# Pacing of the goods loads on the sync queue, and the corner-weight layout on GpSimd spread over the main loop

A Trainium2 kernel in raw Bass, reviewed for correctness before it was run.

## The reference

~~~python
import numpy as np
import jax
import jax.numpy as jnp
def _softmax(x, axis=-1):
    return jax.nn.softmax(x, axis=axis)
def _gelu(x):
    return jax.nn.gelu(x, approximate=True)
def _silu(x):
    return jax.nn.silu(x)
def _sigmoid(x):
    return jax.nn.sigmoid(x)
def _layernorm(x, axis=-1, eps=1e-05):
    m = jnp.mean(x, axis=axis, keepdims=True)
    v = jnp.var(x, axis=axis, keepdims=True)
    return (x - m) / jnp.sqrt(v + eps)
def _scatter_add(tgt, idx, src, axis=0):
    return tgt.at[idx].add(src)
def _segment_sum(src, seg, n):
    return jax.ops.segment_sum(src, seg, n)
kernel_name = 'mk_rec_standalone_d1_rec_r8_9c35a6'
def setup_inputs(seed: int=0):
    np.random.seed(seed)
    _w = jnp.asarray
    def _rec_inputs():
        import jax
        import jax.numpy as jnp
        _rk = jax.random.key(seed)
        r_goods = -6.35064e-05 + 0.99983 * jax.random.normal(jax.random.fold_in(_rk, 1), (2048, 200, 32), jnp.float32)
        r_candidate_ad = -0.00499425 + 1.0058 * jax.random.normal(jax.random.fold_in(_rk, 2), (2048, 32), jnp.float32)
        return (r_goods, r_candidate_ad)
    r_goods, r_candidate_ad = _rec_inputs()
    def _L0_rec_setup():
        import jax, jax.numpy as jnp
        import numpy as np
        B, N, K = (1024, 200, 32)
        HID = 36
        IN_DIM = K * (K + 2)
        key = jax.random.key(seed)
        ks = jax.random.split(key, 4)
        candidate_ad = jax.random.normal(ks[0], (B, K), dtype=jnp.float32)
        goods = jax.random.normal(ks[1], (B, N, K), dtype=jnp.float32)
        W1 = jax.random.normal(ks[2], (IN_DIM, HID), dtype=jnp.float32) * (1.0 / np.sqrt(IN_DIM))
        b1 = jnp.zeros((HID,), dtype=jnp.float32)
        W2 = jax.random.normal(ks[3], (HID, 1), dtype=jnp.float32) * (1.0 / np.sqrt(HID))
        b2 = jnp.zeros((1,), dtype=jnp.float32)
        return {'candidate_ad': candidate_ad, 'goods': goods, 'W1': W1, 'b1': b1, 'W2': W2, 'b2': b2}
    _L0_rec_all = _L0_rec_setup()
    _L0_rec_in = {k: v for k, v in _L0_rec_all.items() if k in ('W1', 'b1', 'W2', 'b2')}
    del _L0_rec_all
    return {'r_goods': r_goods, 'r_candidate_ad': r_candidate_ad, 'L0_rec_W1': _L0_rec_in['W1'], 'L0_rec_b1': _L0_rec_in['b1'], 'L0_rec_W2': _L0_rec_in['W2'], 'L0_rec_b2': _L0_rec_in['b2']}
def reference(r_goods, r_candidate_ad, L0_rec_W1, L0_rec_b1, L0_rec_W2, L0_rec_b2):
    import jax
    import jax.numpy as jnp
    def _L0_rec_ref(candidate_ad, goods, W1, b1, W2, b2):
        import jax, jax.numpy as jnp
        import numpy as np
        B, N, K = (1024, 200, 32)
        HID = 36
        IN_DIM = K * (K + 2)
        Bs, Ns, Ks = goods.shape
        outer = jnp.einsum('bi,bnj->bnij', candidate_ad, goods).reshape(Bs, Ns, Ks * Ks)
        k_b = jnp.broadcast_to(candidate_ad[:, None, :], (Bs, Ns, Ks))
        h1 = jnp.concatenate((k_b, goods, outer), axis=-1)
        act = jax.nn.sigmoid(h1 @ W1 + b1)
        weight = act @ W2 + b2
        out = jnp.sum(goods * weight, axis=1)
        return out
    y = _L0_rec_ref(r_candidate_ad, r_goods, L0_rec_W1, L0_rec_b1, L0_rec_W2, L0_rec_b2)
    return y
_drawn_inputs = setup_inputs
def setup_inputs(seed=0):
    import zlib
    import numpy as np
    out = dict(_drawn_inputs(seed))
    spreads = {'L0_rec_b1': (0.0, 0.352)}
    factors = {}
    for name, (base, spread) in spreads.items():
        noise = np.random.default_rng([zlib.crc32(name.encode()), seed]).standard_normal(out[name].shape)
        drawn = base * np.exp(spread * noise) if base else spread * noise
        out[name] = jnp.asarray(drawn.astype(out[name].dtype))
    for name, factor in factors.items():
        out[name] = (out[name] * factor).astype(out[name].dtype)
    return out
~~~

## The kernel before

This version passed the check below.

~~~python
from contextlib import ExitStack
import concourse.bass as bass
from concourse import mybir
F32 = mybir.dt.float32
BF16 = mybir.dt.bfloat16
ALU = mybir.AluOpType
ACT = mybir.ActivationFunctionType
P = 128
B, N, K, H = 2048, 200, 32, 36
HM = 32
HX = H - HM
UNITS = B // 4
PAIR_U = 8
PAIRS = UNITS // PAIR_U
G_SLOTS = 7
A_SLOTS = 3
LAG = 3
T_MAIN = HM // 4
BANK = 512
STORE = 16
WX_CHUNK = 8
WX_AHEAD = 2
RUN = 16
POOLED_ORDER = (0, 4, 2, 6)
C_W1G = 0
C_W1C = C_W1G + H
C_W1X = C_W1C + HM
C_B1M = C_W1X + 64
C_B1X = C_B1M + 1
C_W2M = C_B1X + 1
C_W2X = C_W2M + 64
C_B2 = C_W2X + 128
C_M1 = C_B2 + 1
C_M2 = C_M1 + 1
C_ALL = C_M2 + 1
def build(nc, goods_t, cand_r, cand_u, w1_outer, small, pick, out_t):
    with ExitStack() as ctx:
        def sb(name, shape, dt=F32):
            return ctx.enter_context(nc.sbuf_tensor(name, shape, dt))
        def ps(name, shape):
            return ctx.enter_context(nc.psum_tensor(name, shape, F32))
        def sem(name):
            return ctx.enter_context(nc.semaphore(name))
        goods = sb("goods", [P, G_SLOTS, PAIR_U, N])
        wm = sb("wm", [P, UNITS // RUN, HM, RUN])
        wxd = sb("wxd", [P, UNITS // 2, 2, HX])
        warm = sb("warm", [P, 1])
        wx = sb("wx", [P, UNITS // 2, 3, 16])
        act = sb("act", [P, A_SLOTS, 4, 2 * N])
        actx = sb("actx", [P, A_SLOTS, N])
        consts = sb("consts", [P, C_ALL])
        pick_sb = sb("pick_sb", [P, 4, P], BF16)
        bias = sb("bias", [P, 4, PAIRS, 2])
        biasx = sb("biasx", [P, PAIRS])
        whole = sb("whole", [P, 2, N])
        rest = sb("rest", [P, N])
        top = sb("top", [P, N], BF16)
        mid = sb("mid", [P, N], BF16)
        stack = sb("stack", [P, 2, N], BF16)
        out_stage = sb("out_stage", [P, UNITS])
        early = act[:, :, :, :].rearrange("p a r n -> p (a r n)")
        cand = early[:, 0:4 * UNITS].rearrange("p (r u) -> p r u", r=4)
        candu = early[:, 4 * UNITS:5 * UNITS]
        w1 = early[:, 5 * UNITS:5 * UNITS + (T_MAIN + 1) * K].rearrange("p (t j) -> p t j", j=K)
        w1g = consts[:, C_W1G:C_W1C]
        w1c = consts[:, C_W1C:C_W1X]
        w1x = consts[:, C_W1X:C_B1M].rearrange("p (s m) -> p s m", s=2)
        b1m = consts[:, C_B1M:C_B1X]
        b1x = consts[:, C_B1X:C_W2M]
        w2m = consts[:, C_W2M:C_W2X].rearrange("p (e m) -> p e m", e=2)
        w2x = consts[:, C_W2X:C_B2].rearrange("p (t m) -> p t m", t=4)
        b2 = consts[:, C_B2:C_M1]
        m1 = consts[:, C_M1:C_M2]
        m2 = consts[:, C_M2:C_ALL]
        z_ps = ps("z_ps", [P, 4, BANK])
        x_ps = ps("x_ps", [P, BANK])
        w_ps = ps("w_ps", [P, BANK])
        s_ps = [ps(f"s_ps{i}", [P, BANK]) for i in range(2)]
        def wb_bank(i, x):
            return z_ps[:, x, :] if i % 2 == 0 else (x_ps, w_ps, s_ps[0], s_ps[1])[x][:, :]
        def z_bank(p, r):
            return z_ps[:, r, :] if r < 3 else (z_ps[:, 3, :], s_ps[0][:, :])[p % 2]
        def s_bank(q, f, s):
            if f == 0:
                return (x_ps, s_ps[1])[s]
            if s == 1:
                return w_ps
            return z_ps[:, 0, :] if q + LAG > PAIRS else s_ps[1]
        STEPS = [T_MAIN] + list(range(T_MAIN))
        def wxd_units(x):
            return wxd[:, :, :, x].rearrange("j (p c) s -> j p s c", c=4)
        def wb_units(x):
            return wb_bank(0, x).rearrange("j (p s c) -> j p s c", s=2, c=4)
        def wm_units(h):
            return wm[:, :, h, :]
        def wb_runs(i, x):
            return wb_bank(i, x).rearrange("j (a b) -> j a b", b=RUN)
        consts_loaded = sem("consts_loaded")
        cand_loaded = sem("cand_loaded")
        candu_loaded = sem("candu_loaded")
        w1_loaded = sem("w1_loaded")
        pick_loaded = sem("pick_loaded")
        goods_loaded = [sem(f"goods_loaded{i}") for i in range(G_SLOTS)]
        out_stored = sem("out_stored")
        warm_set = sem("warm_set")
        wx_step = sem("wx_step")
        wb_made = sem("wb_made")
        wb_kept = [sem("wb_kept_act"), sem("wb_kept_dve")]
        bias_made = sem("bias_made")
        bias_kept = sem("bias_kept")
        z_done = sem("z_done")
        x_done = sem("x_done")
        act_done = sem("act_done")
        actx_done = sem("actx_done")
        w_done = sem("w_done")
        w_kept = sem("w_kept")
        part_step = sem("part_step")
        s_done = sem("s_done")
        pooled = sem("pooled")
        block = ctx.enter_context(nc.Block())
        def kept(i, x):
            return 2 * i + x // 2 + 1
        KEPT_ALL = 2 * (T_MAIN + 1)
        def laid_out(k):
            return 1 + 4 * (k + 1)
        @block.sync
        def _(sp):
            sp.dma_start(cand[:, :, :], cand_r[:, :, :]).then_inc(cand_loaded, 16)
            sp.dma_start(candu[:, :], cand_u[:, :]).then_inc(candu_loaded, 16)
            sp.wait_ge(w1_loaded, 16)
            sp.wait_ge(consts_loaded, 16)
            for p in range(PAIRS):
                for j, v in enumerate(POOLED_ORDER):
                    if p >= G_SLOTS:
                        sp.wait_ge(pooled, 4 * (p - G_SLOTS) + j + 1)
                    first = N * (PAIR_U * p + v)
                    sp.dma_start(goods[:, p % G_SLOTS, v:v + 2, :].rearrange("p u n -> p (u n)"),
                                 goods_t[:, first:first + 2 * N]).then_inc(goods_loaded[p % G_SLOTS], 16)
                q = p - G_SLOTS
                if q >= 0 and q % STORE == STORE - 1:
                    first = PAIR_U * (q + 1 - STORE)
                    sp.dma_start(out_t[:, first:first + PAIR_U * STORE],
                                 out_stage[:, first:first + PAIR_U * STORE]).then_inc(out_stored, 16)
            sp.wait_ge(pooled, 4 * PAIRS)
            first = PAIR_U * (PAIRS - STORE)
            sp.dma_start(out_t[:, first:], out_stage[:, first:]).then_inc(out_stored, 16)
            sp.wait_ge(out_stored, 16 * (PAIRS // STORE))
        @block.gpsimd
        def _(pool):
            nc.gpsimd.memset(wx[:, :, :, :], 0.0).then_inc(wx_step, 1)
            def lay_out(k):
                of = slice(4 * WX_CHUNK * k, 4 * WX_CHUNK * (k + 1))
                for r in range(4):
                    rows = slice(32 * r, 32 * r + 32)
                    nc.gpsimd.tensor_copy(wx[rows, of, 0::2, HX * r:HX * r + HX], wxd[rows, of, :, :]).then_inc(wx_step, 1)
                    pool.wait_ge(wx_step, 4 * k + r + 2)
            pool.wait_ge(wx_step, 1)
            pool.wait_ge(wb_kept[0], kept(0, 2))
            pool.wait_ge(wb_kept[1], kept(0, 3))
            for k in range(WX_AHEAD):
                lay_out(k)
            pool.wait_ge(consts_loaded, 16)
            for q in range(PAIRS):
                pool.wait_ge(w_kept, q + 1)
                nc.gpsimd.tensor_scalar(top[:, :], whole[:, q % 2, :], m1, None, ALU.mult).then_inc(part_step, 1)
                pool.wait_ge(part_step, 4 * q + 1)
                nc.gpsimd.tensor_tensor(rest[:, :], whole[:, q % 2, :], top[:, :], ALU.subtract).then_inc(part_step, 1)
                pool.wait_ge(part_step, 4 * q + 2)
                nc.gpsimd.tensor_scalar(mid[:, :], rest[:, :], m2, None, ALU.mult).then_inc(part_step, 1)
                pool.wait_ge(part_step, 4 * q + 3)
                if q >= 2:
                    pool.wait_ge(s_done, 2 * (q - 1))
                nc.gpsimd.tensor_tensor(stack[:, q % 2, :], rest[:, :], mid[:, :], ALU.subtract).then_inc(part_step, 1)
                k = q // WX_CHUNK + WX_AHEAD
                if q % WX_CHUNK == 0 and k < PAIRS // WX_CHUNK:
                    pool.wait_ge(part_step, 4 * q + 4)
                    lay_out(k)
        @block.tensor
        def _(pe):
            pe.wait_ge(w1_loaded, 16)
            pe.wait_ge(cand_loaded, 16)
            def step(i):
                for x in range(4):
                    if i == 1 and x < 2:
                        pe.wait_ge(bias_kept, x + 1)
                    if i >= 2:
                        pe.wait_ge(wb_kept[x % 2], kept(i - 2, x))
                    for c in range(4):
                        last = nc.tensor.matmul(wb_bank(i, x)[32 * c:32 * c + 32, :],
                                                w1[32 * x:32 * x + 32, STEPS[i], :],
                                                cand[32 * x:32 * x + 32, c, :], start=True, stop=True)
                    last.then_inc(wb_made, 1)
            step(0)
            pe.wait_ge(consts_loaded, 16)
            for c in range(4):
                src = cand[0:K, :, :].rearrange("i r (p s c) -> i c r p s", s=2, c=4)
                last = nc.tensor.matmul(x_ps[32 * c:32 * c + 32, :], w1c[0:K, :], src[:, c],
                                        start=True, stop=True)
            last.then_inc(bias_made, 1)
            pe.wait_ge(candu_loaded, 16)
            for s in range(2):
                for c in range(4):
                    src = candu[:, :].rearrange("i (p s c) -> i s c p", s=2, c=4)
                    last = nc.tensor.matmul(w_ps[32 * c:32 * c + 32, 0:PAIRS], w1x[:, s, :], src[:, s, c],
                                            start=s == 0, stop=s == 1)
            last.then_inc(bias_made, 1)
            for i in range(1, T_MAIN + 1):
                step(i)
            pe.wait_ge(wb_kept[0], KEPT_ALL)
            pe.wait_ge(wb_kept[1], KEPT_ALL)
            def products(p):
                pe.wait_ge(goods_loaded[p % G_SLOTS], 64 * (p // G_SLOTS + 1))
                for s in range(2):
                    for r in range(4):
                        if s == 0 and p >= 1 and r < 3:
                            pe.wait_ge(act_done, 4 * (p - 1) + r + 1)
                        for c in range(4):
                            u = PAIR_U * p + 4 * s + c
                            last = nc.tensor.matmul(z_bank(p, r)[32 * c:32 * c + 32, N * s:N * s + N],
                                                    wm[32 * r:32 * r + 32, u // RUN, :, u % RUN],
                                                    goods[32 * r:32 * r + 32, p % G_SLOTS, 4 * s + c, :],
                                                    start=True, stop=True)
                        if s == 1:
                            last.then_inc(z_done, 1)
            def products_x(p, s):
                if s == 0:
                    if p % WX_CHUNK == 0:
                        pe.wait_ge(wx_step, laid_out(p // WX_CHUNK))
                    if p >= 1:
                        pe.wait_ge(actx_done, p)
                    if p >= LAG:
                        pe.wait_ge(pooled, 4 * (p - LAG) + 1)
                for c in range(4):
                    left = wx[:, 4 * p + c, s:s + 2, :].rearrange("p b m -> p (b m)")
                    last = nc.tensor.matmul(x_ps[32 * c:32 * c + 32, 0:N], left,
                                            goods[:, p % G_SLOTS, 4 * s + c, :], start=s == 0, stop=s == 1)
                if s == 1:
                    last.then_inc(x_done, 1)
            def row_sums(p, step):
                if step == 0:
                    if p >= 1:
                        pe.wait_ge(w_kept, p)
                    if p >= LAG:
                        pe.wait_ge(pooled, 4 * (p - LAG + 1))
                    pe.wait_ge(act_done, 4 * p + 4)
                if step == 2:
                    pe.wait_ge(actx_done, p + 1)
                for t in range(4):
                    if step < 2:
                        first = N * (t // 2)
                        left, right = w2m[:, step, :], act[:, p % A_SLOTS, 2 * (t % 2) + step, first:first + N]
                    else:
                        left, right = w2x[:, t, :], actx[:, p % A_SLOTS, :]
                    last = nc.tensor.matmul(w_ps[32 * t:32 * t + 32, 0:N], left, right,
                                            start=step == 0, stop=step == 2)
                if step == 2:
                    last.then_inc(w_done, 1)
            def spread(q, f):
                if q == 0 and f == 0:
                    pe.wait_ge(pick_loaded, 16)
                if f == 0:
                    pe.wait_ge(part_step, 4 * q + 4)
                p = q + LAG
                if f == 0:
                    pe.wait_ge(actx_done, min(p, PAIRS))
                    if q >= 1:
                        pe.wait_ge(pooled, 4 * q - 1)
                else:
                    pe.wait_ge(w_kept, min(p, PAIRS))
                    pe.wait_ge(pooled, 4 * q + 2 if p <= PAIRS else 4 * q)
                for i in range(2):
                    for s in range(2):
                        rows = slice(64 * s, 64 * s + 64)
                        last = nc.tensor.matmul(s_bank(q, f, s)[:, N * i:N * i + N], pick_sb[rows, 2 * f + i, :],
                                                stack[rows, q % 2, :], start=True, stop=True)
                last.then_inc(s_done, 1)
            for p in range(PAIRS + LAG):
                q = p - LAG
                if p < PAIRS:
                    products(p)
                if p == PAIRS:
                    for step in range(3):
                        row_sums(p - 1, step)
                if q >= 0:
                    spread(q, 0)
                if 1 <= p < PAIRS:
                    for step in range(3):
                        row_sums(p - 1, step)
                if p < PAIRS:
                    products_x(p, 0)
                    products_x(p, 1)
                if q >= 0:
                    spread(q, 1)
        @block.scalar
        def _(sc):
            sc.dma_start(w1[:, :, :], w1_outer[:, :, :]).then_inc(w1_loaded, 16)
            sc.dma_start(consts[:, :], small[:, :]).then_inc(consts_loaded, 16)
            sc.dma_start(pick_sb[:, :, :], pick[:, :, :]).then_inc(pick_loaded, 16)
            sc.wait_ge(warm_set, 1)
            nc.scalar.activation(warm[:, :], warm[:, :], ACT.Sigmoid)
            sc.wait_ge(consts_loaded, 16)
            for i, t in enumerate(STEPS):
                for x in (0, 2):
                    sc.wait_ge(wb_made, 4 * i + x + 1)
                    h = 4 * t + x
                    out, src = (wxd_units(x), wb_units(x)) if i == 0 else (wm_units(h), wb_runs(i, x))
                    nc.scalar.activation(out, src, ACT.Identity, bias=w1g[:, h:h + 1]).then_inc(wb_kept[0], 1)
            sc.wait_ge(bias_kept, 2)
            for p in range(PAIRS):
                if p >= A_SLOTS:
                    sc.wait_ge(w_done, p - A_SLOTS + 1)
                for r in range(4):
                    sc.wait_ge(z_done, 4 * p + r + 1)
                    for s in range(2):
                        last = nc.scalar.activation(act[:, p % A_SLOTS, r, N * s:N * s + N],
                                                    z_bank(p, r)[:, N * s:N * s + N], ACT.Sigmoid,
                                                    bias=bias[:, r, p, s:s + 1])
                    last.then_inc(act_done, 1)
                sc.wait_ge(x_done, p + 1)
                nc.scalar.activation(actx[:, p % A_SLOTS, :], x_ps[:, 0:N], ACT.Sigmoid,
                                     bias=biasx[:, p:p + 1]).then_inc(actx_done, 1)
        @block.vector
        def _(dve):
            nc.vector.memset(warm[:, :], 0.0).then_inc(warm_set, 1)
            dve.wait_ge(consts_loaded, 16)
            for i, t in enumerate(STEPS):
                for x in (1, 3):
                    dve.wait_ge(wb_made, 4 * i + x + 1)
                    h = 4 * t + x
                    out, src = (wxd_units(x), wb_units(x)) if i == 0 else (wm_units(h), wb_runs(i, x))
                    nc.vector.tensor_scalar(out, src, w1g[:, h:h + 1], None, ALU.add).then_inc(wb_kept[1], 1)
                if i == 0:
                    dve.wait_ge(bias_made, 1)
                    nc.vector.tensor_scalar(bias[:, :, :, :].rearrange("p r q s -> p (r q s)"), x_ps[:, :], b1m,
                                            None, ALU.add).then_inc(bias_kept, 1)
                    dve.wait_ge(bias_made, 2)
                    nc.vector.tensor_scalar(biasx[:, :], w_ps[:, 0:PAIRS], b1x, None, ALU.add).then_inc(bias_kept, 1)
            def keep(p):
                dve.wait_ge(w_done, p + 1)
                if p >= 2:
                    dve.wait_ge(part_step, 4 * (p - 2) + 2)
                nc.vector.tensor_scalar(whole[:, p % 2, :], w_ps[:, 0:N], b2, None, ALU.add).then_inc(w_kept, 1)
            def pool_units(q, f):
                dve.wait_ge(s_done, 2 * q + f + 1)
                for s in range(2):
                    for i in range(2):
                        v = 4 * s + 2 * f + i
                        u = PAIR_U * q + v
                        last = nc.vector.tensor_tensor_reduce(
                            goods[:, q % G_SLOTS, v, :], s_bank(q, f, s)[:, N * i:N * i + N], goods[:, q % G_SLOTS, v, :],
                            1.0, 0.0, ALU.mult, ALU.add, out_stage[:, u:u + 1])
                    last.then_inc(pooled, 1)
            for p in range(PAIRS + LAG):
                q = p - LAG
                if p == PAIRS:
                    keep(p - 1)
                if q >= 0:
                    pool_units(q, 0)
                if 1 <= p < PAIRS:
                    keep(p - 1)
                if q >= 0:
                    pool_units(q, 1)
def kernel(r_goods, r_candidate_ad, L0_rec_W1, L0_rec_b1, L0_rec_W2, L0_rec_b2):
    import numpy as np
    import concourse.bacc as bacc
    from concourse.bass_utils import run_bass_kernel_spmd
    f32 = np.float32
    w1 = np.asarray(L0_rec_W1)
    b1 = np.asarray(L0_rec_b1)
    w2 = np.asarray(L0_rec_W2)[:, 0]
    w1_cand, w1_goods, w1_out = w1[:K], w1[K:2 * K], w1[2 * K:].reshape(K, K, H)
    goods = np.asarray(r_goods).reshape(UNITS, 4, N, K)
    goods_t = np.ascontiguousarray(goods.transpose(1, 3, 0, 2)).reshape(P, UNITS * N)
    by_unit = np.asarray(r_candidate_ad).reshape(UNITS, 4, K).transpose(1, 2, 0)
    cand_u = np.ascontiguousarray(by_unit).reshape(P, UNITS)
    cand_r = np.ascontiguousarray(np.tile(by_unit.transpose(1, 0, 2), (4, 1, 1)))
    w1_outer = np.ascontiguousarray(
        w1_out.reshape(K, K, T_MAIN + 1, 4).transpose(3, 0, 2, 1)).reshape(P, T_MAIN + 1, K)
    small = np.zeros((P, C_ALL), f32)
    small[:, C_W1G:C_W1C] = np.tile(w1_goods, (4, 1))
    small[:, C_W1C:C_W1X] = np.tile(w1_cand[:, :HM], (4, 1))
    w1x = np.zeros((4, K, 2, 2, 4, HX), f32)
    w2m = np.zeros((4, HM, 2, 32), f32)
    w2x = np.zeros((4, 2, 4, HX, 4, 32), f32)
    masks = np.zeros((4, 32, 2), f32)
    pick = np.zeros((2, 2, 32, 4, 4, 32), mybir.dt.np(BF16))
    for r in range(4):
        half, e = divmod(r, 2)
        for c in range(4):
            three = slice(12 * e + 3 * c, 12 * e + 3 * c + 3)
            w2m[c, :, e, three] = w2[:HM, None]
            pick[:, half, three, c, r, :] = 1.0
            masks[:, 12 * e + 3 * c + 1:12 * e + 3 * c + 3, 0] = 1.0
            masks[:, 12 * e + 3 * c + 2, 1] = 1.0
            for s in range(2):
                w2x[c, s, r, :, 2 * s + half, three] = w2[HM:, None]
        for s in range(2):
            w1x[r, :, s, s, r, :] = w1_cand[:, HM:]
    small[:, C_W1X:C_B1M] = w1x.reshape(P, 64)
    small[:, C_B1M] = np.tile(b1[:HM], 4)
    small[:, C_B1X] = np.tile(b1[HM:], 32)
    small[:, C_W2M:C_W2X] = w2m.reshape(P, 64)
    small[:, C_W2X:C_B2] = w2x.reshape(P, 128)
    small[:, C_B2] = np.asarray(L0_rec_b2)[0]
    small[:, C_M1:C_ALL] = masks.reshape(P, 2)
    nc = bacc.Bacc("TRN2", target_bir_lowering=False, num_devices=1)
    arrays, args = {}, []
    for name, a in (("goods_t", goods_t), ("cand_r", cand_r), ("cand_u", cand_u), ("w1_outer", w1_outer),
                    ("small", small), ("pick", pick.reshape(P, 4, P))):
        arrays[name] = a
        args.append(nc.dram_tensor(name, a.shape, mybir.dt.from_np(a.dtype), kind="ExternalInput").ap())
    out_t = nc.dram_tensor("out_t", (P, UNITS), F32, kind="ExternalOutput").ap()
    build(nc, *args, out_t)
    r = run_bass_kernel_spmd(nc, [arrays], core_ids=[0])
    got = np.asarray(r.results[0]["out_t"]).reshape(4, K, UNITS).transpose(2, 0, 1)
    return np.ascontiguousarray(got.reshape(B, K))
~~~

## The change

The goods loads used to be issued as soon as their slot was pooled. Each of the four loads of a pair is now also tied to a chosen point of the pair three places earlier (`AHEAD = 3`), so transfers spread evenly over an iteration. The GpSimd layout of the `wx` weights, which ran as a burst of four copies once every eight pairs, now runs as one copy on every second pair. Arithmetic, buffers and bank assignments stay as they were.

~~~diff
--- before.py
+++ after.py
@@ -12,8 +12,9 @@
 UNITS = B // 4
 PAIR_U = 8
 PAIRS = UNITS // PAIR_U
 G_SLOTS = 7
+AHEAD = 3
 A_SLOTS = 3
 LAG = 3
 T_MAIN = HM // 4
 BANK = 512
@@ -128,12 +129,23 @@
             sp.dma_start(cand[:, :, :], cand_r[:, :, :]).then_inc(cand_loaded, 16)
             sp.dma_start(candu[:, :], cand_u[:, :]).then_inc(candu_loaded, 16)
             sp.wait_ge(w1_loaded, 16)
             sp.wait_ge(consts_loaded, 16)
+            def in_iteration(i, j):
+                if j == 0:
+                    sp.wait_ge(actx_done, i)
+                if j == 1:
+                    sp.wait_ge(z_done, 4 * i + 1)
+                if j == 2:
+                    sp.wait_ge(act_done, 4 * i + 1)
+                if j == 3:
+                    sp.wait_ge(act_done, 4 * i + 3)
             for p in range(PAIRS):
                 for j, v in enumerate(POOLED_ORDER):
                     if p >= G_SLOTS:
                         sp.wait_ge(pooled, 4 * (p - G_SLOTS) + j + 1)
+                    if p > AHEAD:
+                        in_iteration(p - AHEAD, j)
                     first = N * (PAIR_U * p + v)
                     sp.dma_start(goods[:, p % G_SLOTS, v:v + 2, :].rearrange("p u n -> p (u n)"),
                                  goods_t[:, first:first + 2 * N]).then_inc(goods_loaded[p % G_SLOTS], 16)
                 q = p - G_SLOTS
@@ -147,19 +159,19 @@
             sp.wait_ge(out_stored, 16 * (PAIRS // STORE))
         @block.gpsimd
         def _(pool):
             nc.gpsimd.memset(wx[:, :, :, :], 0.0).then_inc(wx_step, 1)
-            def lay_out(k):
+            def lay_out(k, r):
                 of = slice(4 * WX_CHUNK * k, 4 * WX_CHUNK * (k + 1))
-                for r in range(4):
-                    rows = slice(32 * r, 32 * r + 32)
-                    nc.gpsimd.tensor_copy(wx[rows, of, 0::2, HX * r:HX * r + HX], wxd[rows, of, :, :]).then_inc(wx_step, 1)
-                    pool.wait_ge(wx_step, 4 * k + r + 2)
+                rows = slice(32 * r, 32 * r + 32)
+                nc.gpsimd.tensor_copy(wx[rows, of, 0::2, HX * r:HX * r + HX], wxd[rows, of, :, :]).then_inc(wx_step, 1)
+                pool.wait_ge(wx_step, 4 * k + r + 2)
             pool.wait_ge(wx_step, 1)
             pool.wait_ge(wb_kept[0], kept(0, 2))
             pool.wait_ge(wb_kept[1], kept(0, 3))
             for k in range(WX_AHEAD):
-                lay_out(k)
+                for r in range(4):
+                    lay_out(k, r)
             pool.wait_ge(consts_loaded, 16)
             for q in range(PAIRS):
                 pool.wait_ge(w_kept, q + 1)
                 nc.gpsimd.tensor_scalar(top[:, :], whole[:, q % 2, :], m1, None, ALU.mult).then_inc(part_step, 1)
@@ -171,11 +183,11 @@
                 if q >= 2:
                     pool.wait_ge(s_done, 2 * (q - 1))
                 nc.gpsimd.tensor_tensor(stack[:, q % 2, :], rest[:, :], mid[:, :], ALU.subtract).then_inc(part_step, 1)
                 k = q // WX_CHUNK + WX_AHEAD
-                if q % WX_CHUNK == 0 and k < PAIRS // WX_CHUNK:
+                if q % 2 == 0 and k < PAIRS // WX_CHUNK:
                     pool.wait_ge(part_step, 4 * q + 4)
-                    lay_out(k)
+                    lay_out(k, q % WX_CHUNK // 2)
         @block.tensor
         def _(pe):
             pe.wait_ge(w1_loaded, 16)
             pe.wait_ge(cand_loaded, 16)
~~~

## The check

The check is the build for the chip, then a run in the instruction-level simulator with its race detector on. The run must end, and the outputs must be finite and agree with the reference within bounds. The ways it can end:

A. it passes
B. a data race: two accesses to the same memory (SBUF, PSUM or DRAM) that nothing orders, a PSUM bank conflict among them
C. a semaphore race: a wait that different increments can meet, or an increment or clear that is not ordered with a wait and can change what the wait sees
D. deadlock or hang: instructions wait on each other for ever, whether the build finds the cycle, the simulator stops, or the run times out
E. NaN or inf turns up in an output or on the way
F. wrong values: finite, but they differ from the reference by more than the check allows
G. a read of memory that was never written or still holds another tile's data, or an access out of bounds
H. the build refuses the kernel: no space, an operand or instruction that the hardware rules do not allow, or a check of the builder such as low-precision accumulation
I. the chip stops the program with an error

## The review, before the run

The change adds waits on the sync engine and moves GpSimd copies to later points. The main risks are therefore a cyclic wait, a wrong semaphore count, or a consumer that runs ahead of a moved copy.

**Sync waits, deadlock.** PAIRS is 64. For `p > AHEAD`, `i = p - 3` runs from 1 to 60. The strongest new wait is `act_done >= 4*i + 3`, at most 243 of 256 increments.
- It needs `products(i)` through r = 2, the activations of pair i, and `w_done >= i - 2`. That last count is `row_sums(i-3)`, which PE issues in iteration i-2.
- `products(i)` waits on goods of pair i, and the sync engine issued those three pairs earlier. Nothing up to that point needs goods of pair i+1 or later.
- The older wait, `pooled >= 4*(p-7)+j+1`, concerns pair i-4. It is pooled in iteration i-1, before iteration i, so the two waits do not conflict.

At the start, pairs 0 to 3 load with no pacing. Pair 4, j = 0 needs `actx_done >= 1`, which only pair 0 feeds. Pair 4, j = 3 needs `act_done >= 7`, which only pairs 0 and 1 feed. Pair 6 needs `act_done >= 15` (pair 3, loaded) and hence `w_done >= 1`, from PE iteration 1. No cycle was found.

**Who increments.** `actx_done` and `act_done` come only from ScalarE and `z_done` only from TensorE, each in program order. The `wait_ge` values are cumulative and nothing clears them. No wait can be met by a foreign increment.

**Goods slots.** Seven slots, reused by pair p+7. The overwrite is still guarded by the `pooled` wait in `POOLED_ORDER` (0, 4, 2, 6). That matches `pool_units`: f=0 finishes v 0–1 then 4–5, f=1 finishes 2–3 then 6–7. The PE reads of the old pair come before its `spread`, and that comes before `pooled`. The new waits only add order. `goods_loaded` still receives 4 × 16 = 64 per pair, matching `64 * (p // G_SLOTS + 1)`. The `out_t` stores are untouched: those in the loop still follow the j = 3 pooled wait, and the last follows `pooled >= 4 * PAIRS`.

**`wx` layout counts.** The memset gives 1. The prologue does k = 0, 1 with r = 0..3 and reaches 9. In the loop, `q % WX_CHUNK // 2` parses as `(q % 8) // 2`, giving 0, 1, 2, 3 at q % 8 = 0, 2, 4, 6. The index `k = q // 8 + 2` is constant across those four.
- The first loop copy (k=2, r=0) raises the count to 10, and its own wait is `4*2 + 0 + 2 = 10`.
- The last (k=7, r=3, at q=46) raises it to 33, and `4*7 + 3 + 2 = 33`. That is 24 loop copies, 33 in total.
- The guard `k < 8` stops after q = 47.

**`wx` consumer.** `products_x` waits for `laid_out(k) = 4k + 5` at p = 8k, exactly the count after r = 3 of chunk k. Chunk 2 is finished at q = 6 and needed at p = 16. Chunk 7 is finished at q = 46 and needed at p = 56.
- GpSimd at q = 6 needs `w_kept >= 7` and `s_done >= 10`, both from iteration 7, so PE blocking at p = 16 cannot starve it.
- Writes go to entries 32k..32k+31 of `wx` while PE reads entries of earlier chunks, so concurrent accesses are disjoint. The source `wxd` was ordered once by the `wb_kept` waits.

**GpSimd scratch.** `top`, `rest`, `mid` and `stack` keep their `part_step` and `s_done` waits. The next `rest` write waits for `4*(q+1) + 1`, so stack of q is complete. The extra `part_step >= 4*q + 4` on even q waits on an increment already issued by the same engine. `whole` is still guarded by `4*(p-2) + 2` in `keep`.

**Banks, shapes, dtypes, numerics.** No PSUM bank, operand shape, alignment or operation changes. Each copy has the same access pattern as before, so build legality and initialisation carry over.

The least trusted place is the interplay of the `pooled` wait and `in_iteration` on the single in-order sync queue. The numbers above show a prefetch of at least two whole pairs and no backward edge.

Chances: A 95%, B 1%, C 1%, D 2%, E 0%, F 0.5%, G 0%, H 0.5%, I 0%.

Forecast: A

## The result

The version passed the check. It also gave the right result on a Trainium2 chip.

## An earlier try

An earlier version of this change failed with a data race:

~~~text
RaceCondition: Serialization hazard (Pool instruction with Q7 core 0 reading SBUF partitions 32-47 then Pool instruction with Q7 core 2 reading SBUF partitions 32-47): the earlier instruction is Pool instruction #11 and engine Pool is only synchronized with Pool instructions through #9 when the current instruction issues; two Q7 cores both reading, or both writing, the same 16 SBUF partitions at the same time can corrupt data and hang the Pool engine (seen on trn2 hardware). Make the Pool engine wait for the earlier instruction's completion before it issues the current one.
Earlier instruction:
I-797 :  PL TensorCopy out=[dt.float32@wx_set+394756:[[12288, 32], [48, 32], [32, 2], [1, 4]]] in=[dt.float32@wxd_set+65792:[[2048, 32], [1, 256]]]  update:S[wx_step]++1
Current instruction:
[cut]
~~~

From that version to this one:

~~~diff
--- before.py
+++ after.py
@@ -164,6 +164,7 @@
                 of = slice(4 * WX_CHUNK * k, 4 * WX_CHUNK * (k + 1))
                 rows = slice(32 * r, 32 * r + 32)
                 nc.gpsimd.tensor_copy(wx[rows, of, 0::2, HX * r:HX * r + HX], wxd[rows, of, :, :]).then_inc(wx_step, 1)
+                pool.wait_ge(wx_step, 4 * k + r + 2)
             pool.wait_ge(wx_step, 1)
             pool.wait_ge(wb_kept[0], kept(0, 2))
             pool.wait_ge(wb_kept[1], kept(0, 3))
@@ -184,6 +185,7 @@
                 nc.gpsimd.tensor_tensor(stack[:, q % 2, :], rest[:, :], mid[:, :], ALU.subtract).then_inc(part_step, 1)
                 k = q // WX_CHUNK + WX_AHEAD
                 if q % 2 == 0 and k < PAIRS // WX_CHUNK:
+                    pool.wait_ge(part_step, 4 * q + 4)
                     lay_out(k, q % WX_CHUNK // 2)
         @block.tensor
         def _(pe):
~~~

## Why

**Pool instructions against each other.** The earlier try decides here. It differs by two missing waits and failed with a "Serialization hazard" between two Pool instructions whose Q7 cores both read partitions 32-47.

The earlier instruction can be located from its patterns. Its input is `wxd_set+65792`, and a row of `wxd` holds 256 * 2 * 4 = 2048 elements. Since 65792 = 32 * 2048 + 256, it starts at partition 32, 256 elements into the row. A chunk covers 32 entries of 8 elements, so this is k = 1, r = 1, a prologue copy. Its output agrees: 394756 = 32 * 12288 + 32 * 48 + 4.

The message shows Q7 core 0 reading partitions 32-47 for this 32-row copy, while the later instruction reads them with core 2. The later instruction is cut. A 128-partition instruction of the main loop would put core 2 there, which makes the `top` step a likely partner, but the text does not name it.

The two orders in this version are:
- **Copy, then the next Pool instruction:** `pool.wait_ge(wx_step, 4 * k + r + 2)`. The memset gives 1, earlier chunks 4k, this chunk r + 1. The sum is 4k + r + 2, so the wait is met only when this copy has completed.
- **`stack` step, then a copy:** `pool.wait_ge(part_step, 4 * q + 4)`. The `stack` step is the fourth increment of iteration q. If the core assignment in the message holds for r = 1, 2 and 3, a copy on those rows would meet the 128-partition step on other cores.

By the message the hazard needs no shared address: it is two Q7 cores both reading, or both writing, the same 16 partitions at the same time. Both lines were restored together. The report has a copy as the earlier instruction, so it bears directly on the first wait. Restoring either line alone was not run.

**Layout counts.** `lay_out(k, q % WX_CHUNK // 2)` gives r = 0, 1, 2, 3 at q % 8 = 0, 2, 4, 6 with k fixed at q // 8 + 2. The last copy is q = 46, k = 7, r = 3, and `wx_step` ends at 33. The slip `q % (WX_CHUNK // 2)` would give r = 0, 2, 0, 2. At q = 2 the count would be 11 and the wait 4 * 2 + 2 + 2 = 12, so Pool would hang (not run).

**Layout before use.** `pe.wait_ge(wx_step, laid_out(p // WX_CHUNK))` asks for 4k + 5 at p = 8k, the count after r = 3. Chunk 2 is complete in Pool's q = 6, which needs PE and VectorE iteration 7, and is needed at p = 16.

**Sync pacing.** In code order PE's `products(i)` stands in iteration i, and the loads of pair i were issued before those of pair i + 3, where `in_iteration(i, j)` waits. The largest wait, `act_done >= 4 * i + 3`, needs goods only through pair i and `w_done >= i - 2`. The highest value is 243 of 256. With `AHEAD = 0`, the j = 1 load of pair p would wait for `z_done >= 4 * p + 1`, which comes from the products of pair p. PE's `goods_loaded` wait for that pair needs all four loads, so both would stop (not run).

**Slot reuse.** The `pooled` wait is unchanged and still precedes each overwrite. The new waits add order and remove none.

The evidence does not settle whether the pacing or the spread layout saves time, nor how close the prefetch runs to starving PE.

## On a chip

This version also gave the right result on a Trainium2 chip, but one run does not show that every timing there behaves the same. The Trainium skill's GPSIMD Engine Reference says consecutive Pool instructions are no barrier between Q7 cores, and the tool message says that an overlap of the kind it reports in the earlier try can corrupt data and hang the Pool engine, as seen on trn2 hardware. The two waits in the code, not the single right run, are the ground for trusting it on this point.

## The review in hindsight

The forecast was right. The deciding steps were the exact counts: `wx_step` reaching 33 with each copy's own wait matching, and the trace showing that pair i needs no goods later than pair i.

There is one real omission. The review wrote, correctly as far as it goes, "The extra `part_step >= 4*q + 4` on even q waits on an increment already issued by the same engine", which reads as if the line were merely harmless. It likewise used `pool.wait_ge(wx_step, 4 * k + r + 2)` only as a count to check. The earlier try lacked exactly these two lines and failed with a race.

The review's argument that writes and reads are disjoint concerned addresses of `wx` between PE and Pool. It never asked how a 32-row copy and a 128-row step divide partitions among the Q7 cores, so the riskiest property of the moved copies was kept safe by lines whose purpose went unnamed.

## What to carry to other kernels

When small-partition GpSimd copies are moved between full-partition GpSimd instructions, check for a completion wait on both sides of each copy, even where the addresses differ. A wait on the engine's own earlier increment should not be taken as redundant there, because issue order does not order the Q7 cores. When a burst is spread over loop trips, recount the semaphore for every trip and compare it with both the copy's own wait and the consumer's.
